# A change to a kernel

A Trainium2 kernel in raw Bass. Each change is traced through the code before it is run; then its result is given, and at the end why.

## The inputs

From the reference program:

~~~python
kernel_name = 'mk_prb_d1_jaxref_r4_63e233'
~~~

The reference program's inputs, by name, type and shape:

~~~text
L0_attn_hidden_states: float32 [8, 1024, 256]
L0_attn_Wq: float32 [256, 256]
L0_attn_Wk: float32 [256, 256]
L0_attn_Wv: float32 [256, 256]
L0_attn_Wo: float32 [256, 256]
L0_ffn_wqkv: float32 [2, 256, 1536]
L0_ffn_q_scale: float32 [2, 64]
L0_ffn_k_scale: float32 [2, 64]
L0_ffn_wo: float32 [2, 512, 256]
L0_ffn_ln_g: float32 [2, 256]
L0_ffn_ln_b: float32 [2, 256]
L0_ffn_w1: float32 [2, 256, 1364]
L0_ffn_b1: float32 [2, 1364]
L0_ffn_w2: float32 [2, 682, 256]
L0_ffn_b2: float32 [2, 256]
~~~

## The kernel

This version passes the check below. Parts that the changes do not touch are left out, as marked.

~~~python
from contextlib import ExitStack
import numpy as np
import concourse.bass as bass
from concourse import mybir
F32 = mybir.dt.float32
BF16 = mybir.dt.bfloat16
ALU = mybir.AluOpType
ACT = mybir.ActivationFunctionType
AX = mybir.AxisListType.X
P = 128
DIM = 256
KC = DIM // P
TILES = 8
SEQ = P * TILES
TH, TD = 16, 16
GROUPS, GH = 4, 4
VP = 32
VALUES = (slice(0, TD), slice(TD, VP))
ONE = (TD, 0)
SLOTS = 6
SW = SLOTS * TD
TEPS = 32 * 1e-12
LAYERS, HEADS, HD = 2, 8, 64
INNER = HEADS * HD
HID = 682
FB = 6
FLAST = HID - (FB - 1) * P
GATE_ROW = 64
HALF = P // 2
BAND = P + HALF
FULL = (FB - 1) * P
ENDS = GATE_ROW + FLAST
UPW = 2 * FULL + ENDS
LN_EPS = 1e-5
Q_SLOTS, K_SLOTS = (0, 0, 0, 1, 1, 2), (0, 1, 2, 0, 1, 0)
STEPS = [[(0, 0, 0)], [(0, 1, 0)], [(1, 0, P), (3, 0, 0)], [(1, 1, 0)], [(2, 0, 2 * P), (6, 1, 0)], [(2, 1, 0)], [(3, 1, 0)], [(4, 1, 0)],
         [(5, 1, P), (7, 1, 0)]]
def taylor_block(nc, B, x, wqk, wv, wo, ident, causal, earlier, eps_rows, keep_rows, later, xn_d, attn_d, parts_d, xnT_d,
                 id_s, ao, rot, qks_s, last_stored):
    with ExitStack() as ctx:
        def sb(name, shape, dt=F32):
            return ctx.enter_context(nc.sbuf_tensor(name, shape, dt))
        def sem(name):
            return ctx.enter_context(nc.semaphore("t_" + name))
        ps = ctx.enter_context(nc.psum_tensor("t_ps", [P, 8, 512], F32))
        RING = 3
        wqk_s = sb("wqk_s", [P, KC, 512])
        wv_s = sb("wv_s", [P, KC, TH * TD])
        wo_s = sb("two_s", [P, GROUPS // 2, DIM])
        causal_s = sb("causal_s", [P, 2 * P])
        earlier_s = sb("earlier_s", [TILES, TILES])
        eps_s = sb("eps_s", [P, 2])
        keep_s = sb("keep_s", [P, 2])
        four_s = sb("four_s", [P, 1])
        mhalf = sb("mhalf", [P, TILES])
        xs = sb("xs", [P, TILES, DIM])
        xn = sb("xn", [P, TILES, DIM])
        xnT = sb("xnT", [P, KC, 1 + SEQ])
        xsum = sb("xsum", [P, KC, TILES])
        st = sb("t_st", [P, TILES, 6])
        mv = sb("t_mv", [P, TILES, 2])
        ve = sb("t_ve", [P, TILES])
        rstd = sb("t_rstd", [P, TILES])
        PARTS = 6
        parts = sb("parts", [P, PARTS, 3, 512], BF16)
        rest = sb("rest", [P, 2, 512])
        vals = sb("vals", [P, TILES, TH, VP])
        qkT = [sb(f"qkT{i}", [SW, 2, GH, SEQ], BF16) for i in range(2)]
        weights = sb("weights", [P, RING * GH, 512])
        bsum = sb("bsum", [TILES, TH, VP])
        before = sb("before", [P, GROUPS, TILES])
        yT = sb("yT", [P, GROUPS, SEQ])
        den = sb("den", [P, SEQ])
        den_flat = sb("den_flat", [P, GH * SEQ // P])
        const_in = sem("const_in")
        later_in = sem("later_in")
        ones_set = sem("ones_set")
        x_in = sem("x_in")
        stored = sem("stored")
        stats = sem("stats")
        var_ready = sem("var_ready")
        rstd_ready = sem("rstd_ready")
        xn_ready = sem("xn_ready")
        xnT_ps = sem("xnT_ps")
        xnT_ready = sem("xnT_ready")
        xnT_stored = sem("xnT_stored")
        v_ps = sem("v_ps")
        v_ready = sem("v_ready")
        qk_ps = sem("qk_ps")
        high = sem("high")
        rest_ready = sem("rest_ready")
        mid = sem("mid")
        low = sem("low")
        parts_out = [sem(f"parts_out{i}") for i in range(2)]
        qkT_in = [sem(f"qkT_in{i}") for i in range(2)]
        xsum_ready = sem("xsum_ready")
        bsum_ps = sem("bsum_ps")
        bsum_ready = sem("bsum_ready")
        before_ps = sem("before_ps")
        before_ready = sem("before_ready")
        score_ps = sem("score_ps")
# ... lines 102 to 119 left out
        CONST_IN = 16 * len(consts)
        NS = len(STEPS)
        BLOCKS = 8
        DIAGONALS = {0: [(0, P)], 2: [(0, 2 * P)], 4: [(0, P), (2 * P, P)], 7: [(0, P)], 8: [(0, 2 * P)]}
        DIAG_STEPS = list(DIAGONALS)
        LAST_STEP = [max(i for i, step in enumerate(STEPS) if any(h == half for j, h, o in step)) for half in range(2)]
        def first_column(j, half):
            return max(0, P * j - 512 * half)
        def unit_bank(n):
            return 2 + 2 * (n % RING)
        def block_bank(m):
            return (4, 5, 2, 3)[m % 4]
        def by_parity(heads, odd):
            return heads.rearrange("p (a o h) d -> p a o h d", o=2, h=GH)[:, :, odd]
        def block_rows(m):
            return m // 2 % 2, m // 4 * P, m % 2 * 512
        block = ctx.enter_context(nc.Block())
        @block.sync
        def _(sp):
            def load(b):
                sp.dma_start(xs[:, :, :], x[b].rearrange("(t p) d -> p t d", p=P)).then_inc(x_in, 16)
            def invert(b, g):
                i, row = b * (GROUPS - 1) + g, ONE[g % 2]
                sp.wait_ge(yT_ready, 2 * (b * GROUPS + g) + 2)
                sp.dma_start(den_flat[:, :], yT[row:P:VP, g, :]).then_inc(den_in, 16)
                sp.wait_ge(den_inverse, i + 1)
                if g >= 1:
                    sp.wait_ge(y_group, i)
                sp.dma_start(den[row:P:VP, :], den_flat[:, :]).then_inc(den_out, 16)
            def store_xn(b):
                sp.wait_ge(xn_ready, b * TILES + TILES)
                sp.dma_start(xn_d[b].rearrange("(t p) d -> p t d", p=P), xn[:, :, :]).then_inc(stored, 16)
            def store_xnT(b):
                sp.wait_ge(xnT_ready, b * TILES + TILES)
                sp.dma_start(xnT_d[b].rearrange("c p t -> p c t"), xnT[:, :, :]).then_inc(xnT_stored, 16)
            def store_attn(b):
                sp.wait_ge(ao_ready, b * TILES + TILES)
                sp.dma_start(attn_d[b].rearrange("(t p) d -> p t d", p=P), ao[:, :, :]).then_inc(stored if b + 1 < B else last_stored, 16)
            def store_parts(b, m):
                a, row, col = block_rows(m)
                if b >= 1 and m in (0, BLOCKS // 2):
                    for i in range(2):
                        sp.wait_ge(qkT_in[i], 16 * 2 * SLOTS * (2 * b))
                sp.wait_ge(low, b * BLOCKS + m + 1)
                sp.dma_start(parts_d[a, :, row:row + P, col:col + 512].rearrange("s r n -> r s n"), parts[:, m % PARTS, :, :])\
                    .then_inc(parts_out[m // (BLOCKS // 2)], 16)
            def load_heads(b, g):
                if g >= 2 or b >= 1:
                    sp.wait_ge(score_ps, (b * GROUPS + g - 1) * 2 * NS)
                sp.wait_ge(parts_out[g // 2], 16 * (BLOCKS // 2) * (b + 1))
                for a, slots in enumerate((Q_SLOTS, K_SLOTS)):
                    for i, part in enumerate(slots):
                        sp.dma_start(qkT[g % 2][i * TD:(i + 1) * TD, a, :, :],
                                     parts_d[a, part, g * GH * TD:(g + 1) * GH * TD, :].rearrange("(h d) n -> d h n", d=TD))\
                            .then_inc(qkT_in[g % 2], 16)
            def heads(b):
                if b == 0:
                    sp.wait_ge(ones_set, 6 + 2 * TH)
                store_xnT(b)
                for m in range(BLOCKS // 2):
                    store_parts(b, m)
                load_heads(b, 0)
                for m in range(BLOCKS // 2, BLOCKS):
                    store_parts(b, m)
                load_heads(b, 1)
            load(0)
            for dst, src in consts:
                sp.dma_start(dst, src).then_inc(const_in, 16)
            store_xn(0)
            load(1)
            heads(0)
            for b in range(B):
                for g in range(GROUPS - 1):
                    if g + 2 < GROUPS:
                        load_heads(b, g + 2)
                    invert(b, g)
                if b + 1 < B:
                    store_xn(b + 1)
                if b + 2 < B:
                    load(b + 2)
                if b + 1 < B:
                    heads(b + 1)
                store_attn(b)
                if b < len(later):
                    sp.dma_start(*later[b]).then_inc(later_in, 16)
            sp.wait_ge(stored, 16 * (2 * B - 1))
            sp.wait_ge(xnT_stored, 16 * B)
        @block.gpsimd
        def _(pool):
            g = nc.gpsimd
            g.memset(mhalf[:, :], -0.5).then_inc(ones_set, 1)
            g.memset(four_s[:, :], 4.0).then_inc(ones_set, 1)
            g.memset(vals[:, :, :, :], 0.0).then_inc(ones_set, 1)
            g.memset(den[:, :], 1.0).then_inc(ones_set, 1)
            g.memset(bsum[:, :, :], 0.0).then_inc(ones_set, 1)
            pool.wait_ge(ones_set, 5)
            for h in range(TH):
                one = ONE[h // GH % 2]
                g.memset(vals[:, :, h, one:one + 1], 1.0).then_inc(ones_set, 1)
                g.memset(bsum[:, h, one:one + 1], float(P)).then_inc(ones_set, 1)
            g.memset(xnT[:, :, 0:1], 0.0).then_inc(ones_set, 1)
            def root(b):
                pool.wait_ge(var_ready, b + 1)
                g.tensor_tensor(rstd[:, :], ve[:, :], mhalf[:, :], ALU.pow).then_inc(rstd_ready, 1)
            def split(b):
                for m in range(BLOCKS):
                    pool.wait_ge(mid, b * BLOCKS + m + 1)
                    g.tensor_tensor(parts[:, m % PARTS, 2, :], rest[:, m % 2, :], parts[:, m % PARTS, 1, :], ALU.subtract).then_inc(low, 1)
            def normalise(b):
                for n in range(GROUPS - 1):
                    pool.wait_ge(spread, 2 * (b * (GROUPS - 1) + n) + 2)
                    g.tensor_tensor(yT[:, n, :], yT[:, n, :], den[:, :], ALU.mult).then_inc(y_group, 1)
                    if n == 1:
                        pool.wait_ge(y_group, b * (GROUPS - 1) + 2)
                        g.tensor_tensor(yT[:, 1, :], yT[:, 0, :], yT[:, 1, :], ALU.add).then_inc(y_pair, 1)
                    if n == 0 and b + 1 < B:
                        root(b + 1)
            root(0)
            split(0)
            for b in range(B):
                normalise(b)
                if b + 1 < B:
                    split(b + 1)
        @block.vector
        def _(dve):
            v = nc.vector
            def tile_stats(b, t):
                if t == 0:
                    dve.wait_ge(x_in, 16 * b + 16)
                v.bn_stats(st[:, t, :], xs[:, t, :]).then_inc(stats, 1)
            def variances(b):
                dve.wait_ge(stats, (TILES + 1) * b + TILES)
                for t in range(TILES):
                    last = v.bn_aggr(mv[:, t, :], st[:, t, :])
                last.then_inc(stats, 1)
                dve.wait_ge(stats, (TILES + 1) * b + TILES + 1)
                v.tensor_scalar_add(ve[:, :], mv[:, :, 1], LN_EPS).then_inc(var_ready, 1)
            def layer_norm(b, t):
                if t == 0:
                    dve.wait_ge(rstd_ready, b + 1)
                    if b >= 1:
                        dve.wait_ge(stored, 16 * (2 * b - 1))
                v.tensor_scalar(xn[:, t, :], xs[:, t, :], mv[:, t, 0:1], rstd[:, t:t + 1],
                                ALU.subtract, ALU.mult).then_inc(xn_ready, 1)
            def invert_den(b, g):
                dve.wait_ge(den_in, 16 * (b * (GROUPS - 1) + g + 1))
                v.reciprocal(den_flat[:, :], den_flat[:, :]).then_inc(den_inverse, 1)
            def spread_den(b, g):
                dve.wait_ge(den_out, 16 * (b * (GROUPS - 1) + g + 1))
                v.stream_shuffle(den[:, :], den[:, :], [ONE[g % 2]] * 32).then_inc(spread, 1)
                dve.wait_ge(spread, 2 * (b * (GROUPS - 1) + g) + 1)
                v.tensor_scalar_mul(den[:, :], den[:, :], keep_s[:, g % 2:g % 2 + 1]).then_inc(spread, 1)
            def normalise(b, t):
                g, cols = GROUPS - 1, slice(t * P, (t + 1) * P)
                i, odd = b * TILES + t, g % 2
                if t == 0:
                    dve.wait_ge(yT_ready, 2 * (b * GROUPS + GROUPS))
                    dve.wait_ge(y_group, b * (GROUPS - 1) + g)
                else:
                    dve.wait_ge(y_tile, i)
                v.stream_shuffle(den[:, cols], yT[:, g, cols], [ONE[odd]] * 32).then_inc(den_ready, 1)
# ... lines 281 to 287 left out
            def subtract_high(b, m):
                dve.wait_ge(high, b * BLOCKS + m + 1)
                if b >= 1 or m >= 2:
                    dve.wait_ge(low, b * BLOCKS + m - 1)
                v.tensor_tensor(rest[:, m % 2, :], ps[:, block_bank(m), :], parts[:, m % PARTS, 0, :], ALU.subtract).then_inc(rest_ready, 1)
# ... lines 293 to 306 left out
            def attention(b, following):
                def add_before(g, half):
                    tiles = slice(half * TILES // 2, (half + 1) * TILES // 2)
                    if g == 0 and half == 0:
                        dve.wait_ge(before_ready, b + 1)
                    dve.wait_ge(pv_done, (b * GROUPS + g) * NS + LAST_STEP[half] + 1)
                    v.tensor_tensor(yT[:, g, half * 512:(half + 1) * 512].rearrange("p (t n) -> p t n", n=P),
                                    ps[:, half, :].rearrange("p (t n) -> p t n", n=P),
                                    before[:, g, tiles].unsqueeze(2).to_broadcast([P, TILES // 2, P]), ALU.add).then_inc(yT_ready, 1)
                def mask_diagonals(g, i):
                    w = GH * (i % RING)
                    dve.wait_ge(squared, ((b * GROUPS + g) * NS + i) * 2 + 2)
                    for o, width in DIAGONALS[i]:
                        a = weights[:, w:w + GH, o:o + width]
                        last = v.scalar_tensor_tensor(a, a, 16.0, causal_s[:, 0:width].unsqueeze(1).to_broadcast([P, GH, width]),
                                                      ALU.add, ALU.mult)
                    last.then_inc(diag, 1)
                for g in range(GROUPS):
                    mask_diagonals(g, 0)
                    if g >= 1:
                        add_before(g - 1, 1)
                    if following is not None and g == 0:
                        for t in range(4):
                            tile_stats(following, t)
                    mask_diagonals(g, 2)
                    if following is not None:
# ... lines 333 to 335 left out
                        if g == 1:
                            variances(following)
                        if g % 2 and b >= len(later):
                            scale_tables((b - len(later)) * 2 + g // 2)
                        if g >= 2:
# ... lines 341 to 343 left out
                    if g >= 1:
                        invert_den(b, g - 1)
                    if following is not None and g >= 2:
                        for t in range(2, 4):
                            layer_norm(following, (g - 2) * TILES // 2 + t)
# ... lines 349 to 354 left out
            def scale_tables(quarter):
                if quarter == 0:
                    dve.wait_ge(later_in, 16 * len(later))
                for t in range(2 * quarter, 2 * quarter + 2):
                    for l in range(LAYERS):
                        v.tensor_tensor(rot[:, t, l].rearrange("p a b d -> p (a b d)"), rot[:, t, l].rearrange("p a b d -> p (a b d)"),
                                        qks_s[:, l].rearrange("p a b d -> p (a b d)"), ALU.mult)
# ... lines 362 to 375 left out
        def _(act):
# ... lines 377 to 379 left out
            def copy_xT(b, t):
                if t == 0 and b >= 1:
                    act.wait_ge(xnT_stored, 16 * b)
                act.wait_ge(xnT_ps, b * TILES + t + 1)
                a.activation(xnT[:, :, 1 + t * P:1 + (t + 1) * P], ps[:, 2 + t % 2, 0:KC * P].rearrange("p (c n) -> p c n", c=KC),
                             ACT.Copy).then_inc(xnT_ready, 1)
            def copy_v(b, t):
                act.wait_ge(v_ps, b * TILES + t + 1)
                for odd in range(2):
                    last = a.activation(by_parity(vals[:, t], odd)[:, :, :, VALUES[odd]],
                                        by_parity(ps[:, 6 + t % 2, 0:TH * TD].rearrange("p (h d) -> p h d", h=TH), odd), ACT.Copy)
                last.then_inc(v_ready, 1)
            def copy_out(b, t):
                if t == 0 and b == B - 1:
                    act.wait_ge(stored, 16 * (2 * b + 1))
                elif t == 0:
                    act.wait_ge(stored, 16 * (2 * b + 2))
                act.wait_ge(ao_ps, b * TILES + t + 1)
                a.activation(ao[:, t, :], ps[:, t % 2, 0:DIM], ACT.Copy).then_inc(ao_ready, 1)
            def copy_high(b, m):
                if m == 0 and b >= 1:
                    for half in parts_out:
                        act.wait_ge(half, 16 * (BLOCKS // 2) * b)
                if m == PARTS:
                    act.wait_ge(parts_out[0], 16 * (BLOCKS // 2) * (b + 1))
                act.wait_ge(qk_ps, b * BLOCKS + m + 1)
                a.activation(parts[:, m % PARTS, 0, :], ps[:, block_bank(m), :], ACT.Copy).then_inc(high, 1)
            def copy_mid(b, m):
                act.wait_ge(rest_ready, b * BLOCKS + m + 1)
                a.activation(parts[:, m % PARTS, 1, :], rest[:, m % 2, :], ACT.Copy).then_inc(mid, 1)
            def copy_sums(b):
                act.wait_ge(bsum_ps, b + 1)
                for odd in range(2):
                    last = a.activation(by_parity(bsum[:, :, :], odd)[:, :, :, VALUES[odd]],
                                        by_parity(ps[0:TILES, 6, 0:TH * TD].rearrange("p (h d) -> p h d", h=TH), odd), ACT.Copy)
                last.then_inc(bsum_ready, 1)
            def copy_before(b):
                if b >= 1:
                    act.wait_ge(yT_ready, 2 * b * GROUPS)
                act.wait_ge(before_ps, b + 1)
                for odd in range(2):
                    last = a.activation(before[:, odd:GROUPS:2, :],
                                        ps[:, 7, 0:GROUPS * TILES].rearrange("p (g t) -> p g t", t=TILES)[:, odd:GROUPS:2, :],
                                        ACT.Identity, bias=eps_s[:, odd:odd + 1])
                last.then_inc(before_ready, 1)
# ... lines 425 to 450 left out
            def attention(b):
                for s in range(GROUPS * NS):
                    i = b * GROUPS * NS + s
                    for pair in range(2):
                        n = 2 * i + pair
                        act.wait_ge(score_ps, n + 1)
                        if i >= RING:
                            act.wait_ge(pv_done, i - RING + 1)
                        w, bank = GH * (s % RING) + 2 * pair, unit_bank(n)
                        a.activation(weights[:, w:w + 2, :], ps[:, bank:bank + 2, :], ACT.Square, bias=four_s[:, :]).then_inc(squared, 1)
            project(0)
            for b in range(B - 1):
# ... lines 463 to 468 left out
        def _(pe):
            mm, tr = nc.tensor.matmul, nc.tensor.transpose
            pe.wait_ge(const_in, CONST_IN)
            def x_T(b, t):
                pe.wait_ge(xn_ready, b * TILES + t + 1)
                if t >= 2:
                    pe.wait_ge(xnT_ready, b * TILES + t - 1)
                for c in range(KC):
                    last = tr(ps[:, 2 + t % 2, c * P:(c + 1) * P], xn[:, t, c * P:(c + 1) * P], id_s[:, :])
                last.then_inc(xnT_ps, 1)
            def values(b, t):
                pe.wait_ge(xnT_ready, b * TILES + t + 1)
                if t >= 2:
                    pe.wait_ge(v_ready, b * TILES + t - 1)
                for c in range(KC):
                    last = mm(ps[:, 6 + t % 2, 0:TH * TD], xnT[:, c, 1 + t * P:1 + (t + 1) * P], wv_s[:, c, :], start=(c == 0), stop=(c == KC - 1))
                last.then_inc(v_ps, 1)
            def heads(b, m):
                a, row, col = block_rows(m)
                f = a * TH * TD + row
                pe.wait_ge(xnT_ready, b * TILES + TILES)
                if m >= 4:
                    pe.wait_ge(rest_ready, b * BLOCKS + m - 3)
                for c in range(KC):
                    last = mm(ps[:, block_bank(m), :], wqk_s[:, c, f:f + P], xnT[:, c, 1 + col:1 + col + 512], start=(c == 0), stop=(c == KC - 1))
                last.then_inc(qk_ps, 1)
            def out_project(b, t):
                if t == 0:
                    pe.wait_ge(y_pair, b + 1)
                pe.wait_ge(y_ready, b * TILES + t + 1)
                if t >= 2:
                    pe.wait_ge(ao_ready, b * TILES + t - 1)
                for n in range(GROUPS // 2):
                    last = mm(ps[:, t % 2, 0:DIM], yT[:, 2 * n + 1, t * P:(t + 1) * P], wo_s[:, n, :], start=(n == 0), stop=(n == GROUPS // 2 - 1))
                last.then_inc(ao_ps, 1)
            def tile_sums(b):
                pe.wait_ge(xsum_ready, b + 1)
                pe.wait_ge(v_ready, b * TILES + TILES)
                for c in range(KC):
                    last = mm(ps[0:TILES, 6, 0:TH * TD], xsum[:, c, :], wv_s[:, c, :], start=(c == 0), stop=(c == KC - 1))
                last.then_inc(bsum_ps, 1)
            def sums_before(b):
                pe.wait_ge(bsum_ready, b + 1)
                for g in range(GROUPS):
                    last = mm(ps[:, 7, g * TILES:(g + 1) * TILES], bsum[:, g * GH:(g + 1) * GH, :].rearrange("p h d -> p (h d)"),
                              earlier_s[:, :], start=True, stop=True)
                last.then_inc(before_ps, 1)
# ... lines 516 to 589 left out
def taylor_constants():
    k = np.arange(P)
    t = np.arange(TILES)
    causal = (k[:, None] <= k[None, :]).astype(np.float32)
    earlier = 16.0 * (t[:, None] < t[None, :])
    one = np.stack([k % VP == row for row in ONE], 1)
    return np.tile(causal, (1, 2)), earlier.astype(np.float32), np.where(one, TEPS, 0.0).astype(np.float32), np.where(one, 0.0, 1.0).astype(np.float32)
def transformer_block(nc, PAIRS, x, xn_d, attn_d, xnT_d, wqkv_s, wo, w1, b1, w2, ln, id_s, rot, masks_s, last_stored, out):
    with ExitStack() as ctx:
        def sb(name, shape, dt=F32):
            return ctx.enter_context(nc.sbuf_tensor(name, shape, dt))
        def sem(name):
            return ctx.enter_context(nc.semaphore("f_" + name))
        def of_thread(name):
            return [[sem(f"{name}{s}{l}") for l in range(LAYERS)] for s in range(2)]
        def of_stream(name):
            return [sem(f"{name}{s}") for s in range(2)]
        ps = ctx.enter_context(nc.psum_tensor("f_ps", [P, 8, 512], F32))
        SCORES = (0, 1, 2, 3)
        XT, HNT, K, V, Q, KT, QT, OT, WO, DOWN = 4, 5, 4, 5, 5, 4, 5, 6, 7, 3
        UP = (6, 7, 4)
# ... lines 611 to 616 left out
        def per_thread(name, shape):
            return [[sb(f"{name}{s}{l}", shape) for l in range(LAYERS)] for s in range(2)]
        def per_stream(name, shape):
            return [sb(f"{name}{s}", shape) for s in range(2)]
# ... lines 621 to 624 left out
        vw = per_thread("vw", [P, 4, INNER])
# ... lines 626 to 641 left out
        pT = sb("pT", [P, HEADS + HEADS // 2, P])
# ... lines 643 to 701 left out
        pT_ready = sem("pT_ready")
# ... lines 703 to 720 left out
        REST_IN = 16 * 3
        EDGES, ZEROED = 1 + 2, 1 + 10 * LAYERS
        STREAMS = range(2)
        PAIRS_OF_HEADS = [(0, 2), (1, 3), (4, 6), (5, 7)]
        MIDDLE, OWN, OLDEST, NEWEST = range(4)
        ROUNDS = PAIRS * TILES
        SLOTS = 4 * ROUNDS
        block = ctx.enter_context(nc.Block())
        AHEAD = 2
        ORDER = [(s, 0, it) for it in range(AHEAD) for s in STREAMS]
# ... lines 731 to 735 left out
        NUMBER = {step: n for n, step in enumerate(ORDER)}
        def step_of(j):
            return (j,) + ORDER[j] if 0 <= j < SLOTS else None
        FIRST_FFN = 3
        def steps_at(j):
            return step_of(j + 1), step_of(j), step_of(j - 1), step_of(j - 2), step_of(j - 3)
        def run(eng, slot):
            for j in range(-1, SLOTS + 3):
                if j == FIRST_FFN:
                    eng.wait_ge(rest_in, REST_IN)
                slot(*steps_at(j))
        def mask_of(it):
            return masks_s[:, min(it % TILES, 1), :]
        def some(count):
            return not isinstance(count, int) or count > 0
        def middle_of(step):
            n, s, l, it = step
            return NUMBER[s, 0, it]
        def chances(h):
            k = h // 2 % 2
            return pr[:, h // 4 * 2 + h % 2, k * BAND:k * BAND + BAND]
        def last_tile(it):
            return isinstance(it, int) and it == ROUNDS - 1
        x_rows, xn_rows, attn_rows, out_rows = [d.rearrange("b t d -> (b t) d") for d in (x, xn_d, attn_d, out)]
        @block.sync
        def _(sp):
            def rows_of(s, it):
                return bass.ds(it * P + s * PAIRS * SEQ, P)
            def load_xn(s, it):
                sp.dma_start(xin[s][:, :], xn_rows[rows_of(s, it), :]).then_inc(xn_in[s], 16)
            def load_hT(s, it):
                t = it % TILES * P
                rows = xnT_d[s * PAIRS + it // TILES]
                sp.dma_start(hT[s][0][:, 0:P], rows[1, :, t:t + P]).then_inc(hT_in[s], 16)
                sp.dma_start(hT[s][0][:, P + 1:2 * P + 1], rows[0, :, t + 1:t + 1 + P]).then_inc(hT_in[s], 16)
            def load_residual(s, it):
                if s == 1 and it == ROUNDS - TILES:
                    sp.wait_ge(last_stored, 16)
                sp.dma_start(xres[s][:, 0, :], x_rows[rows_of(s, it), :]).then_inc(res_in[s], 16)
                sp.dma_start(xres[s][:, 1, :], attn_rows[rows_of(s, it), :]).then_inc(res_in[s], 16)
            def shift(step):
                n, s, l, it = step
                sp.wait_ge(x1_ready, n + 1)
                sp.dma_start(xsh[s][l][1:113, :], x1[s][l][0:112, P:DIM]).then_inc(shifted[s][l], 16)
                sp.dma_start(xsh[s][l][113:P, :], x1[s][l][112:P - 1, P:DIM]).then_inc(shifted[s][l], 16)
            def keep_k(step):
                n, s, l, it = step
                sp.wait_ge(score_ps, 4 * n + 4)
                sp.dma_start(kT[s][l][:, :, 0:P], kT[s][l][:, :, P:2 * P]).then_inc(k_kept[s][l], 16)
            def keep_v(step):
                n, s, l, it = step
                sp.wait_ge(oT_ps, n + 1)
                sp.dma_start(vw[s][l][0:HALF, MIDDLE, :], vw[s][l][HALF:P, OWN, :]).then_inc(v_kept[s][l], 16)
                sp.dma_start(vw[s][l][0:HALF, OLDEST, :], vw[s][l][0:HALF, OWN, :]).then_inc(v_kept[s][l], 16)
                sp.dma_start(vw[s][l][HALF:P, OLDEST, :], vw[s][l][0:HALF, OWN, :]).then_inc(v_kept[s][l], 16)
            def place_v(step):
                n, s, l, it = step
                sp.wait_ge(v_ready, n + 1)
                sp.dma_start(vw[s][l][HALF:P, MIDDLE, :], vw[s][l][0:HALF, OWN, :]).then_inc(v_placed[s][l], 16)
                sp.dma_start(vw[s][l][0:HALF, NEWEST, :], vw[s][l][HALF:P, OWN, :]).then_inc(v_placed[s][l], 16)
            def carry(step):
                n, s, l, it = step
                begins = (it % TILES + 1) // TILES
                sp.wait_ge(hn_ready, n + 1)
                sp.sem_inc(passed_sp, 1)
                sp.dma_start(xsh[s][l][0:1, :], x1[s][l][P - 1:P, bass.ds(begins * P + P, P)]).then_inc(carried[s][l], 16)
            def store(step):
                n, s, l, it = step
                sp.wait_ge(x2_ready, n + 1)
                sp.dma_start(out_rows[rows_of(s, it), :], yout[s][:, :]).then_inc(y_out[s], 16)
# ... lines 806 to 843 left out
        def _(pool):
# ... lines 845 to 850 left out
            for l in range(LAYERS):
                for s in STREAMS:
                    g.memset(kT[s][l][:, :, 0:P], 0.0).then_inc(zeroed, 1)
                    g.memset(vw[s][l][0:HALF, MIDDLE, :], 0.0).then_inc(zeroed, 1)
                    g.memset(vw[s][l][:, OLDEST, :], 0.0).then_inc(zeroed, 1)
                    g.memset(x1[s][l][:, DIM:], 0.0).then_inc(zeroed, 1)
                    g.memset(xsh[s][l][0:1, :], 0.0).then_inc(zeroed, 1)
            g.memset(act_u[:, FB - 1, :], 1.0).then_inc(zeroed, 1)
            pool.wait_ge(edges_zero, EDGES)
            def ln_root(step):
                n, s, l, it = step
                pool.wait_ge(var_ready, n + 1)
                g.tensor_tensor(rstd[:, :], ve[:, :], mhalf[:, 0:1], ALU.pow).then_inc(rstd_ready, 1)
            def turn(step, a, ready, rotated, done):
                n, s, l, it = step
                heads = slice(a * HEADS, a * HEADS + HEADS)
                pool.wait_ge(ready, n + 1)
                if some(n):
                    pool.wait_ge(rotated, n)
                pool.sem_inc(passed_pool, 1)
                for half in range(2):
                    f, z = slice(half * 32, half * 32 + 32), slice(32 - half * 32, 64 - half * 32)
                    sines = rot[:, bass.ds(it % TILES, 1), l, 1, a, f].to_broadcast([P, HEADS, 32])
                    g.tensor_tensor(turned[:, heads, f], qk[:, heads, z], sines, ALU.mult).then_inc(done, 1)
            def norm_k(step):
                n, s, l, it = step
                if some(n):
                    pool.wait_ge(k_unit, n)
                pool.wait_ge(ssqk_ready, n + 1)
                g.tensor_tensor(rnorm[:, HEADS:], ssq[:, HEADS:], mhalf[:, HEADS:], ALU.pow).then_inc(knorm_ready, 1)
            def norm_q(step):
                n, s, l, it = step
                if some(n):
                    pool.wait_ge(exped, 4 * n)
                pool.wait_ge(ssqq_ready, n + 1)
                g.tensor_tensor(rnorm[:, :HEADS], ssq[:, :HEADS], mhalf[:, :HEADS], ALU.pow).then_inc(qnorm_ready, 1)
            def residual(step):
                n, s, l, it = step
                pool.wait_ge(res_in[s], 32 * it + 32)
                g.tensor_tensor(xres[s][:, 0, :], xres[s][:, 0, :], xres[s][:, 1, :], ALU.add).then_inc(xb_ready[s], 1)
                pool.wait_ge(xb_ready[s], 2 * it + 1)
                pool.wait_ge(x1_ready, n + 1)
                g.tensor_tensor(xb[s][:, :], xres[s][:, 0, :], x1[s][l][:, 0:DIM], ALU.add).then_inc(xb_ready[s], 1)
            def slot(nxt, cur, att, nrm, ffn):
                if cur:
                    turn(cur, 1, k_ready, k_rotated, k_turned)
                    turn(cur, 0, q_ready, q_rotated, q_turned)
                    norm_k(cur)
                    norm_q(cur)
                if nrm:
                    ln_root(nrm)
                if nrm and nrm[2] == 1:
                    residual(nrm)
            run(pool, slot)
        @block.vector
        def _(dve):
            v = nc.vector
            def cosines(step, a, ready, done):
                n, s, l, it = step
                heads = slice(a * HEADS, a * HEADS + HEADS)
                dve.wait_ge(ready, n + 1)
                dve.sem_inc(passed_dve, 1)
                table = rot[:, bass.ds(it % TILES, 1), l, 0, a, :].to_broadcast([P, HEADS, HD])
                v.tensor_tensor(cosine[:, heads, :], qk[:, heads, :], table, ALU.mult).then_inc(done, 1)
            def squares(step, a, sq_ready, normed, summed, done):
                n, s, l, it = step
                heads = slice(a * HEADS, a * HEADS + HEADS)
                if some(n):
                    dve.wait_ge(normed, n)
                dve.wait_ge(sq_ready, n + 1)
                v.reduce_sum(ssq[:, heads], sq[:, heads, :], AX).then_inc(summed, 1)
                dve.wait_ge(summed, n + 1)
                v.tensor_scalar_max(ssq[:, heads], ssq[:, heads], 1e-24).then_inc(done, 1)
            def rotate(step, a, cosd, turned_by, done):
                n, s, l, it = step
                heads = slice(a * HEADS, a * HEADS + HEADS)
                dve.wait_ge(cosd, n + 1)
                dve.wait_ge(turned_by, 2 * n + 2)
                v.tensor_tensor(qk[:, heads, :], cosine[:, heads, :], turned[:, heads, :], ALU.add).then_inc(done, 1)
            def unit_k(step):
                n, s, l, it = step
                dve.wait_ge(k_rotated, n + 1)
                dve.wait_ge(knorm_ready, n + 1)
                v.tensor_tensor(qk[:, HEADS:, :], qk[:, HEADS:, :], rnorm[:, HEADS:].unsqueeze(2).to_broadcast([P, HEADS, HD]),
                                ALU.mult).then_inc(k_unit, 1)
            def mask_scores(step, p):
                n, s, l, it = step
                heads = PAIRS_OF_HEADS[p]
                both_heads = slice(heads[0], heads[1] + 1, 2)
                dve.wait_ge(score_ps, 4 * n + p + 1)
                dve.sem_inc(passed_dve, 1)
                for k, h in enumerate(heads):
                    last = v.tensor_tensor_reduce(out=chances(h), in0=ps[:, SCORES[p], k * 256:k * 256 + BAND],
                                                  in1=mask_of(it)[:, HALF - k * HALF:HALF - k * HALF + BAND],
                                                  scale=1.0, scalar=-3.0e38, op0=ALU.add, op1=ALU.max, accum_out=nmax[:, h:h + 1])
                last.then_inc(masked, 1)
# ... lines 947 to 951 left out
            def normalise(step, q):
                n, s, l, it = step
                four = slice(4 * q, 4 * q + 4)
                dve.wait_ge(exped, 4 * n + 2 * q + 2)
                v.reciprocal(rsum[:, four], psum[:, four]).then_inc(rsum_ready, 1)
                dve.wait_ge(rsum_ready, 2 * n + q + 1)
                for h in range(4 * q, 4 * q + 4):
                    last = v.tensor_scalar_mul(chances(h), chances(h), rsum[:, h:h + 1])
                    if h % 2:
                        last.then_inc(prob, 1)
            def add_attention(step):
                n, s, l, it = step
                xprev = xin[s][:, :] if l == 0 else xmid[s][:, it % 2, :]
                if l == 0:
                    dve.wait_ge(xn_in[s], 16 * it + 16)
                if some(it):
                    dve.wait_ge(carried[s][l], 16 * it)
                dve.wait_ge(wo_ps, n + 1)
                v.tensor_tensor(x1[s][l][:, 0:DIM], ps[:, WO, 0:DIM], xprev, ALU.add).then_inc(x1_ready, 1)
# ... lines 971 to 983 left out
            def layer_norm(step):
                n, s, l, it = step
                dve.wait_ge(rstd_ready, n + 1)
                v.tensor_scalar(hn[:, 0:P], x1[s][l][:, 0:P], mv[:, 0:1], rstd[:, :], ALU.subtract, ALU.mult)
                v.tensor_scalar(hn[:, P:DIM], xsh[s][l][:, :], mv[:, 0:1], rstd[:, :], ALU.subtract, ALU.mult).then_inc(hn_ready, 1)
            def copy_hnT(step):
                n, s, l, it = step
                if n == 0:
                    dve.wait_ge(ln_in, 16)
                dve.wait_ge(hnT_ps, n + 1)
                for c in range(KC):
                    last = v.tensor_scalar(hnT[:, c, :], ps[:, HNT, c * P:(c + 1) * P], ln_s[:, l, 0, c:c + 1], ln_s[:, l, 1, c:c + 1],
                                           ALU.mult, ALU.add)
                last.then_inc(hnT_ready, 1)
            def gated(step):
                n, s, l, it = step
                for j in range(FB):
                    rows = P if j < FB - 1 else FLAST
                    if j % 2 == 0:
                        dve.wait_ge(gate_ready, 3 * n + j // 2 + 1)
                    v.scalar_tensor_tensor(act_u[0:rows, j, :], ps[0:rows, UP[j // 2], (j % 2) * 256:(j % 2) * 256 + P],
                                           b1_s[0:rows, l, 0, j:j + 1], act_u[0:rows, j, :], ALU.add, ALU.mult).then_inc(u_ready, 1)
            def add_ffn(step):
                n, s, l, it = step
                if l == 0:
                    dve.wait_ge(down_ps, n + 1)
                    v.tensor_tensor(xmid[s][:, it % 2, :], ps[:, DOWN, 0:DIM], x1[s][l][:, 0:DIM], ALU.add).then_inc(x2_ready, 1)
                else:
                    if some(it):
                        dve.wait_ge(y_out[s], 16 * it)
                    dve.wait_ge(xb_ready[s], 2 * it + 2)
                    dve.wait_ge(down_ps, n + 1)
                    v.tensor_tensor(yout[s][:, :], ps[:, DOWN, 0:DIM], xb[s][:, :], ALU.add).then_inc(x2_ready, 1)
# ... lines 1017 to 1048 left out
        def _(act):
            a = nc.scalar
            act.wait_ge(edges_zero, EDGES)
            def copy_hT(step):
                n, s, l, it = step
                if l == 0:
                    return
                a.activation(hT[s][l][:, 0:1], hT[s][l][:, P:P + 1], ACT.Copy, scale=mask_of(it)[:, 2 * P:2 * P + 1]).then_inc(edge[s][l], 1)
                act.wait_ge(edge[s][l], it + 1)
                act.wait_ge(xT_ps, 2 * it + s + 1)
                a.activation(hT[s][l][:, 1:1 + 2 * P], ps[:, XT, 0:2 * P], ACT.Copy).then_inc(hT_ready, 1)
            def copy_part(step, i, b, part_ps, ready):
                n, s, l, it = step
                act.wait_ge(part_ps, n + 1)
                a.activation(qk[:, i * HEADS:i * HEADS + HEADS, :].rearrange("p h d -> p (h d)"), ps[:, b, :], ACT.Copy).then_inc(ready, 1)
            def square(step, i, ready, summed, done):
                n, s, l, it = step
                heads = slice(i * HEADS, i * HEADS + HEADS)
                if some(n):
                    act.wait_ge(summed, n)
                act.wait_ge(ready, n + 1)
                a.activation(sq[:, heads, :], qk[:, heads, :], ACT.Square).then_inc(done, 1)
            def copy_v(step):
                n, s, l, it = step
                if some(it):
                    act.wait_ge(v_kept[s][l], 48 * it)
                act.wait_ge(v_ps, n + 1)
                a.activation(vw[s][l][:, OWN, :], ps[:, V, :], ACT.Copy).then_inc(v_ready, 1)
            def copy_kT(step):
                n, s, l, it = step
                if some(it):
                    act.wait_ge(k_kept[s][l], 16 * it)
                act.wait_ge(kT_ps, n + 1)
                a.activation(kT[s][l][:, :, P:2 * P], ps[:, KT, :].rearrange("p (c n) -> p c n", n=P), ACT.Copy).then_inc(kT_ready, 1)
            def copy_qT(step):
                n, s, l, it = step
                act.wait_ge(qT_ps, n + 1)
                a.activation(qT[:, :, :], ps[:, QT, :].rearrange("p (c n) -> p c n", n=P), ACT.Copy).then_inc(qT_ready, 1)
            def exps(step, p):
                n, s, l, it = step
                act.wait_ge(nmax_ready, 4 * n + p + 1)
                for h in PAIRS_OF_HEADS[p]:
                    last = a.activation(chances(h), chances(h), ACT.Exp, bias=nmax[:, h:h + 1], scale=rnorm[:, h:h + 1],
                                        accum_out=psum[:, h:h + 1])
                last.then_inc(exped, 1)
            def copy_pT(step):
                n, s, l, it = step
                for i in range(3):
                    act.wait_ge(pT_ps, 3 * n + i + 1)
                    a.activation(pT[:, 4 * i:4 * i + 4, :].rearrange("p a n -> p (a n)"), ps[:, i, :], ACT.Copy).then_inc(pT_ready, 1)
            def copy_oT(step):
                n, s, l, it = step
                act.wait_ge(oT_ps, n + 1)
                a.activation(oT[:, :, :].rearrange("p (z y) n -> p y z n", y=2),
                             ps[:, OT:OT + 2, 0:2 * P].rearrange("p y (z n) -> p y z n", n=P), ACT.Copy).then_inc(oT_ready, 1)
            def gelus(step):
# ... lines 1105 to 1107 left out
                for j in range(FB):
                    if j % 2 == 0:
                        act.wait_ge(up_ps, 3 * n + j // 2 + 1)
                    if j < FB - 1:
                        last = a.activation(act_u[:, j, :], ps[:, UP[j // 2], (j % 2) * 256 + P:(j % 2) * 256 + 2 * P], ACT.Gelu,
                                            bias=b1_s[:, l, 1, j:j + 1])
                    else:
                        last = a.activation(act_u[0:FLAST, j, :], ps[GATE_ROW:GATE_ROW + FLAST, UP[j // 2], 256:256 + P], ACT.Gelu,
                                            bias=b1_s[GATE_ROW:GATE_ROW + FLAST, l, 1, j:j + 1])
# ... lines 1117 to 1146 left out
        def _(pe):
            mm, tr = nc.tensor.matmul, nc.tensor.transpose
            def x_T(step):
                n, s, l, it = step
                if l == 0:
                    return
                pe.wait_ge(x2_ready, middle_of(step) + 1)
                tr(ps[:, XT, 0:P], xmid[s][:, it % 2, P:DIM], id_s[:, :])
                tr(ps[:, XT, P:2 * P], xmid[s][:, it % 2, 0:P], id_s[:, :]).then_inc(xT_ps, 1)
            def project(step, i, b, done):
                n, s, l, it = step
                if l == 0:
                    pe.wait_ge(hT_in[s], 32 * it + 32)
                    if n:
                        pe.wait_ge(kT_ready, n)
                        pe.wait_ge(qT_ready, n)
                else:
                    pe.wait_ge(hT_ready, 2 * it + s + 1)
                for c in range(KC):
                    rows = hT[s][l][:, 0:P] if c else hT[s][l][:, P + 1:2 * P + 1]
                    last = mm(ps[:, b, :], rows, wqkv_s[:, l, c, i * INNER:(i + 1) * INNER], start=(c == 0), stop=(c == KC - 1))
                last.then_inc(done, 1)
            def heads_T(step, i, b, done):
                for h in range(0, HEADS, 2):
                    last = tr(ps[:, b, h // 2 * P:(h // 2 + 1) * P],
                              qk[:, i * HEADS + h:i * HEADS + h + 2, :].rearrange("p h d -> p (h d)"), id_s[:, :])
                last.then_inc(done, 1)
            def scores(step, att, ffn, p):
                n, s, l, it = step
                if p == 0 and n == 0:
                    pe.wait_ge(zeroed, ZEROED)
                if p == 0:
                    pe.wait_ge(kT_ready, n + 1)
                    pe.wait_ge(qT_ready, n + 1)
                if p == 0 and not att and some(n):
                    pe.wait_ge(pT_ready, 3 * n)
                if p == 2 and ffn:
                    pe.wait_ge(x2_ready, ffn[0] + 1)
                for k in range(2):
                    middle, corner = k * 256 + k * HALF, k * 256 + (1 - k) * P
                    for q in (p, p + 1):
                        h = PAIRS_OF_HEADS[q][k]
                        r = slice(h % 2 * HD, h % 2 * HD + HD)
                        for half in range(2):
                            rows = slice(half * HALF, half * HALF + HALF)
                            mm(ps[rows, SCORES[q], middle:middle + P], qT[r, h // 2, rows], kT[s][l][r, h // 2, HALF:HALF + P],
                               start=True, stop=True)
                    for q in (p, p + 1):
                        h = PAIRS_OF_HEADS[q][k]
                        r = slice(h % 2 * HD, h % 2 * HD + HD)
                        for half in range(2):
                            rows = slice(half * HALF, half * HALF + HALF)
                            last = mm(ps[rows, SCORES[q], corner:corner + HALF], qT[r, h // 2, rows],
                                      kT[s][l][r, h // 2, half * BAND:half * BAND + HALF], start=True, stop=True)
                        if k == 1:
                            last.then_inc(score_ps, 1)
            def prob_T(step):
                n, s, l, it = step
                pe.wait_ge(masked, 4 * n + 4)
                for h in range(HEADS):
                    if h % 2 == 0:
                        pe.wait_ge(prob, 4 * n + h // 2 + 1)
                    last = tr(ps[:, h // 4, (h % 4) * P:(h % 4 + 1) * P], pr[:, h // 4 * 2 + h % 2, h // 2 % 2 * 2 * P:h // 2 % 2 * 2 * P + P], id_s[:, :])
                    if h % 4 == 3:
                        last.then_inc(pT_ps, 1)
                for p in range(HEADS // 2):
                    last = tr(ps[:, 2, p * P:(p + 1) * P], pr[:, p, P:2 * P], id_s[:, :])
                last.then_inc(pT_ps, 1)
            def attend(step):
                n, s, l, it = step
                pe.wait_ge(v_ready, n + 1)
                pe.wait_ge(v_placed[s][l], 32 * it + 32)
                def place_of(h):
                    return slice(h % 2 * HD, h % 2 * HD + HD), OT + h // 2 % 2, h // 4 * P
                for h in range(HEADS):
                    if h in (0, 2):
                        pe.wait_ge(pT_ready, 3 * n + h // 2 + 1)
                    part, bank, c = place_of(h)
                    mm(ps[part, bank, c:c + P], vw[s][l][:, MIDDLE, h * HD:(h + 1) * HD], pT[:, h, :], start=(h < 4), stop=False,
                       skip_group_check=True)
                pe.wait_ge(pT_ready, 3 * n + 3)
                for four in range(2):
                    for half in range(2):
                        for k in range(4):
                            h = 4 * four + (0, 2, 1, 3)[k]
                            part, bank, c = place_of(h)
                            r = slice(h // 2 % 2 * HALF, h // 2 % 2 * HALF + HALF)
                            vals = OLDEST if half == 0 else NEWEST if h // 2 % 2 == 0 else OWN
                            last = mm(ps[part, bank, c + half * HALF:c + half * HALF + HALF], vw[s][l][r, vals, h * HD:(h + 1) * HD],
                                      pT[r, HEADS + 2 * four + h % 2, half * HALF:half * HALF + HALF], start=False, stop=(half == 1),
                                      skip_group_check=True)
                last.then_inc(oT_ps, 1)
            def out_project(step):
                n, s, l, it = step
                if n == 0:
                    pe.wait_ge(wo_in, 16)
                pe.wait_ge(oT_ready, n + 1)
                for c in range(INNER // P):
                    last = mm(ps[:, WO, 0:DIM], oT[:, c, :], wo_s[:, l, c, :], start=(c == 0), stop=(c == INNER // P - 1))
                last.then_inc(wo_ps, 1)
            def hn_T(step):
                n, s, l, it = step
                pe.wait_ge(hn_ready, n + 1)
                for c in range(KC):
                    last = tr(ps[:, HNT, c * P:(c + 1) * P], hn[:, c * P:(c + 1) * P], id_s[:, :])
                last.then_inc(hnT_ps, 1)
            def up(step, cur, nrm):
                n, s, l, it = step
                pe.wait_ge(hnT_ready, n + 1)
                if some(n):
                    pe.wait_ge(x2_ready, n)
                for j in range(FB - 1):
                    if j == 2 and nrm:
                        pe.wait_ge(x1_ready, nrm[0] + 1)
                    if j == 4 and cur:
                        pe.wait_ge(k_ready, cur[0] + 1)
                    for half in range(2):
                        o = (j % 2) * 256 + half * P
                        for c in range(KC):
                            last = mm(ps[:, UP[j // 2], o:o + P], w1_s[:, l, c, half * FULL + j * P:half * FULL + j * P + P], hnT[:, c, :],
                                      start=(c == 0), stop=(c == KC - 1))
                    if j % 2:
                        last.then_inc(up_ps, 1)
                for c in range(KC):
                    last = mm(ps[0:ENDS, UP[2], 256:256 + P], w1_s[:, l, c, 2 * FULL:UPW], hnT[:, c, :], start=(c == 0), stop=(c == KC - 1))
                last.then_inc(up_ps, 1)
            def down(step):
                n, s, l, it = step
                for j in range(FB):
                    pe.wait_ge(u_ready, n * FB + max(j + 1, 2))
                    last = mm(ps[:, DOWN, 0:DIM], act_u[:, j, :], w2_s[:, l, j, :], start=(j == 0), stop=(j == FB - 1))
                last.then_inc(down_ps, 1)
            def slot(nxt, cur, att, nrm, ffn):
# ... lines 1280 to 1299 left out
                if att:
                    if nrm and not ffn:
                        pe.wait_ge(x1_ready, nrm[0] + 1)
                    attend(att)
# ... lines 1304 to 1313 left out
def transformer_constants():
    half = np.arange(0, HD, 2, dtype=np.float32)
    inv_freq = (1.0 / np.float32(10000.0) ** (half / np.float32(HD))).astype(np.float32)
    t = np.arange(SEQ, dtype=np.float32)
    freqs = np.concatenate([t[:, None] * inv_freq] * 2, 1)
    base = (half + np.float32(0.4 * HD)) / np.float32(1.4 * HD)
    power = (t - SEQ // 2) / np.float32(P // 2)
    scale = np.concatenate([base[None, :] ** power[:, None]] * 2, 1).astype(np.float32)
    cos, sin = np.cos(freqs), np.sin(freqs)
    sign = np.where(np.arange(HD) < HD // 2, -1.0, 1.0).astype(np.float32)
    tab = np.stack([np.stack([8 * cos * scale, cos / scale]), np.stack([8 * sign * sin * scale, sign * sin / scale])])
    tab = tab.reshape(2, 2, TILES, P, HD).transpose(3, 2, 0, 1, 4).astype(np.float32)
    i, c = np.arange(P)[:, None], np.arange(2 * P)[None, :]
    corner = np.where(i < HALF, c % BAND - P, c % BAND + HALF)
    j = np.where((c >= HALF) & (c < BAND), c - P, corner)
    masks = np.zeros((P, 2, 2 * P + 1), np.float32)
    masks[:, :, :2 * P] = np.where((i < j) | (i > j + P), -3e38, 0.0)[:, None, :]
# ... lines 1331 to 1333 left out
def program(nc, B, d, xn_d, attn_d, parts_d, xnT_d, out):
    with ExitStack() as ctx:
        wqkv_s = ctx.enter_context(nc.sbuf_tensor("wqkv_s", [P, LAYERS, KC, 3 * INNER], F32))
        id_s = ctx.enter_context(nc.sbuf_tensor("id_s", [P, P], F32))
        ao = ctx.enter_context(nc.sbuf_tensor("ao", [P, TILES, DIM], F32))
        rot = ctx.enter_context(nc.sbuf_tensor("rot", [P, TILES, LAYERS, 2, 2, HD], F32))
        qks_s = ctx.enter_context(nc.sbuf_tensor("qks_s", [P, LAYERS, 2, 2, HD], F32))
        masks_s = ctx.enter_context(nc.sbuf_tensor("masks_s", [P, 2, 2 * P + 1], F32))
        last_stored = ctx.enter_context(nc.semaphore("last_stored"))
# ... lines 1343 to 1348 left out
def chunked(w):
    return w.reshape(-1, P, w.shape[-1]).transpose(1, 0, 2)
def kernel(**inputs):
# ... lines 1352 to 1355 left out
    B = x.shape[0]
    f = {k[len("L0_ffn_"):]: v for k, v in a.items() if k.startswith("L0_ffn_")}
    two = a["L0_attn_Wo"].T.reshape(GROUPS // 2, 2, GH, TD, DIM).transpose(0, 2, 1, 3, 4)
# ... lines 1359 to 1370 left out
    scales = np.stack([f["q_scale"], f["k_scale"]], 1)
    scales = np.stack([scales, np.roll(scales, HD // 2, -1)], 1)
    arrays = {
        "x": x,
# ... lines 1375 to 1390 left out
    arrays = {f"{k}_dram": np.ascontiguousarray(v) for k, v in arrays.items()}
    nc = _bacc.Bacc("TRN2", target_bir_lowering=False, num_devices=1)
    d = {k[:-5]: nc.dram_tensor(k, v.shape, mybir.dt.from_np(v.dtype), kind="ExternalInput").ap() for k, v in arrays.items()}
    out = nc.dram_tensor("out_dram", x.shape, F32, kind="ExternalOutput").ap()
    xn_d = nc.dram_tensor("xn_dram", x.shape, F32).ap()
    attn_d = nc.dram_tensor("attn_dram", x.shape, F32).ap()
    parts_d = nc.dram_tensor("parts_dram", (2, 3, TH * TD, SEQ), BF16).ap()
    xnT_d = nc.dram_tensor("xnT_dram", (B, KC, P, 1 + SEQ), F32).ap()
# ... lines 1399 to 1401 left out
~~~

## The check

Each version is built for the chip and then run in the instruction-level simulator with its race detector on. The run must end, and the outputs must be finite and agree with the reference within bounds. A version can fail by a data race, a semaphore race, a deadlock, NaN or inf, wrong values, a read of memory that it has not written, or a refusal by the build. The simulator fills memory that was never written with NaN and refuses most reads of bytes that still belong to an earlier tile.

## Change 1, to the kernel above

~~~diff
--- before.py
+++ after.py
@@ -1218,12 +1218,16 @@
                 pe.wait_ge(v_placed[s][l], 32 * it + 32)
                 def place_of(h):
                     return slice(h % 2 * HD, h % 2 * HD + HD), OT + h // 2 % 2, h // 4 * P
-                for h in range(HEADS):
-                    if h in (0, 2):
-                        pe.wait_ge(pT_ready, 3 * n + h // 2 + 1)
-                    part, bank, c = place_of(h)
-                    mm(ps[part, bank, c:c + P], vw[s][l][:, MIDDLE, h * HD:(h + 1) * HD], pT[:, h, :], start=(h < 4), stop=False,
-                       skip_group_check=True)
+                for four in range(2):
+                    pe.wait_ge(pT_ready, 3 * n + four + 1)
+                    for other in range(2):
+                        for k in range(4):
+                            h = 4 * four + (0, 2, 1, 3)[k]
+                            part, bank, c = place_of(h)
+                            turned_round = h // 2 % 2 != other
+                            r = slice(HALF, P) if turned_round else slice(0, HALF)
+                            mm(ps[part, bank, c:c + P], vw[s][l][r, MIDDLE, h * HD:(h + 1) * HD], pT[r, h, :],
+                               start=(four == 0 and other == 0), stop=False, skip_group_check=True)
                 pe.wait_ge(pT_ready, 3 * n + 3)
                 for four in range(2):
                     for half in range(2):
~~~

### Trace

1. The single hunk is in `attend`. The old loop issued eight matmuls, one per head, over all 128 rows of `vw[s][l][:, MIDDLE, ...]` and `pT[:, h, :]`, with `start=(h < 4)`. The new loop issues sixteen matmuls over 64 rows each. They are indexed by `four`, `other` and `k`, with head order 0, 2, 1, 3, and `r` is `0:64` or `64:128`. Output slices, banks 6 and 7 (`OT + h // 2 % 2`) and columns stay. The `pT_ready` waits move from heads 0 and 2 to the start of each `four`. No semaphore increment changes.

2. Head placement: `place_of` gives h=0 partitions 0:64, bank 6, column 0. h=1 gets 64:128, bank 6, column 0. h=2 gets 0:64, bank 7, column 0, and h=3 gets 64:128, bank 7, column 0. Heads 4 to 7 repeat this at column 128. Each output is 64 by 128 fp32, so columns 0:256 of each bank are used and nothing exceeds a bank.

3. Is the contraction still complete? For h=0, `turned_round` is false at `other=0`, giving rows 0:64, and true at `other=1`, giving 64:128. For h=2 the order is reversed: 64:128, then 0:64. h=1 follows h=0, h=3 follows h=2, and heads 4 to 7 repeat the pattern. Every head receives both halves exactly once, so the sum is the old one apart from fp32 rounding.

4. Do the start flags protect the accumulation? `start=(four == 0 and other == 0)` is true for h=0, 2, 1, 3. These clear bank 6 quadrants 0-1, bank 7 quadrants 0-1, bank 6 quadrants 2-3 and bank 7 quadrants 2-3. Each region is cleared once, before its `other=1` addition. With `four=1` the bits at columns 128:256 are clear, so `other=0` overwrites and `other=1` adds. The corner matmuls keep `start=False` and add. If the writes land one after another, the values are right.

5. Are the operands legal? `vw` and `pT` both take partitions from the same `r`, starting at 0 or 64, and outputs start at 0 or 64. The stationary operand is 64 by 64 and the moving one 64 by 128. These are row tiles 0 and 64 combined with column tiles 0 and 64. Both tensors are fp32, as before.

6. Does splitting the waits expose `pT`? `copy_pT` copy i=0 writes `pT[:, 0:4, :]` and raises the count to 3n+1; copy i=1 writes entries 4:8 and raises it to 3n+2. `four=0` reads heads 0 to 3 after 3n+1, and `four=1` reads 4 to 7 after 3n+2. At n=0 these are 1 and 2; at n=5 they are 16 and 17. At the last step, `SLOTS - 1`, the formula is unchanged. The read itself is covered.

7. Heads 2 and 3 formerly waited for 3n+2 and now enter bank 7 after 3n+1. Could another reader of bank 7 still be active? `add_attention` reads `WO`, bank 7, for the preceding step. When `nrm and not ffn`, the printed slot waits `x1_ready, nrm[0] + 1`; with an ffn step, `up` has the same wait at `j == 2`. The slot's placement of `up`, `prob_T` and `down` is left out, so their full order is not established. The printed waits give no new failure here, since copy 1 follows copy 0 directly on ACT.

8. Are the middle value rows written? Before `attend` come `v_ready, n + 1` and `v_placed[s][l], 32 * it + 32`. The latter covers `place_v`, which writes `vw[HALF:P, MIDDLE]`. Rows 0:64 come from `g.memset(vw[s][l][0:HALF, MIDDLE, :], 0.0)` on the first tile, covered by `zeroed` in `scores`. Later they come from `keep_v`, which `copy_v` awaits with `48 * it` before it raises `v_ready`. Both halves are ready.

9. What can now run together on TensorE? The first eight instructions, as (head, row tile, column tile, bank), are: (0, 0, 0, 6), (2, 64, 0, 7), (1, 0, 64, 6), (3, 64, 64, 7), (0, 64, 0, 6), (2, 0, 0, 7), (1, 64, 64, 6), (3, 0, 64, 7). All K=64 matmuls occupy only half the rows, so matmuls from different row tiles may overlap in the array.

10. The fifth instruction writes bank 6 from row tile 64. The third writes bank 6 from row tile 0, and the first writes exactly the same `ps[0:64, 6, 0:128]` from row tile 0. No semaphore wait stands anywhere among the eight. The Trainium skill's PSUM page says different row tiles cannot access one PSUM bank at the same time, that software must synchronise them, and that two such writes into one bank and quadrant raise a collision, at four or more fp32 columns per matmul. Here there are 128 columns.

11. Does in-order issue close it? The TensorE page says matmuls start and end in program order, yet describes matmuls of different row groups running concurrently with starts about 4 ns apart. Ordered starts and ends therefore do not keep the first and fifth apart. The intervening matmuls belong to tiles other than the first's and may overlap it as well. A possible delay from fp32 or from loading weights is timing, not an ordering edge.

12. Do the later boundaries have the same shape? Instruction 7 is h=1, row tile 64, bank 6. `four=1` begins with h=4, row tile 0, bank 6, and `pT_ready` between them speaks of ACT's copies, not of TensorE's last writes. Within `four=1`, h=4 and h=6 swap row tiles again. At the end h=7 writes bank 7 from row tile 0, and the corner h=2 writes bank 7 from row tile 64; the `3 * n + 3` wait is again only on ACT.

13. Did the old code contain the same pair? In the corner loop `r` uses `h // 2 % 2`, the same expression that picks the bank, so row tile 0 always goes to bank 6 and row tile 64 to bank 7. In `scores`, heads 0, 2 go to bank 0 from rows 0:64 and heads 1, 3 to bank 1 from rows 64:128. The old middle matmuls used all rows, so they could not run beside another tile. The mixture of row tiles in one bank is new.

14. Weighing: arithmetic, start bits, data readiness and operand shapes all close. What stays open is the pair of writes to bank 6, and likewise to bank 7, from row tiles 0 and 64 with no wait between them. It recurs in every step from n=0. A race detector that follows the row-tile rule should report it on the first `attend`. The remaining doubt is whether the detector regards TensorE queue order as sufficient, in which case the version would pass. The forecast is a PSUM bank conflict.

Verdict before the run: it fails with a data race (chance of passing: 30 in 100).

### Result

The version failed with a data race.

~~~text
PsumBankConflict: PSUM bank conflict (core 0): PE WRITE(f_ps) and the earlier PE WRITE(f_ps) both use PSUM bank 6, partitions 0-31, and nothing orders them: the earlier instruction is PE instruction #3705 and engine PE is only synchronized with PE instructions through #3688. PSUM collision: two Tensor Engine matmuls from different row tiles (stationary operands at SBUF partitions 0 and 64, tiling mode 64x64) write the same PSUM bank quadrant (partitions 0-63 and 0-63) without ordering. The PE array runs different row tiles of one tiling mode concurrently; on trn2 this is NRT error 1004 (PSUM_COLLISION) at 4 or more fp32 columns per matmul and silently wrong sums at 1-2 columns.
Prior Instruction I-34154 :  PE Matmult wait:S[f_pT_ready]>=1 out=[dt.float32@f_ps_set+3072:[[4096, 64], [1, 128]]] in=[dt.float32@pT_set:[[1536, 64], [1, 128]], dt.float32@vw00_set:[[2048, 64], [1, 64]]] start_tensor_calc=True stop_tensor_calc=False tile_size=(64, 64) tile_position=(0, 0) 
Current Instruction I-34158 :  PE Matmult out=[dt.float32@f_ps_set+3072:[[4096, 64], [1, 128]]] in=[dt.float32@pT_set+98304:[[1536, 64], [1, 128]], dt.float32@vw00_set+131072:[[2048, 64], [1, 64]]] start_tensor_calc=False stop_tensor_calc=False tile_size=(64, 64) tile_position=(64, 0) 
~~~

## Trying a fix

Step 10 found this pair. I-34154 is head 0 at `other=0`, tile_position (0, 0); I-34158 is head 0 at `other=1`, (64, 0). PE #3705 lies beyond the synchronised #3688. Running both `other=1` groups first leaves one boundary to order, since `other=0` shares the corner loop's mapping.

~~~diff
--- before.py
+++ after.py
@@ -701,4 +701,5 @@
         pT_ps = sem("pT_ps")
         pT_ready = sem("pT_ready")
+        turned_ps = sem("turned_ps")
         oT_ps = sem("oT_ps")
         oT_ready = sem("oT_ready")
@@ -1219,7 +1220,11 @@
                 def place_of(h):
                     return slice(h % 2 * HD, h % 2 * HD + HD), OT + h // 2 % 2, h // 4 * P
-                for four in range(2):
-                    pe.wait_ge(pT_ready, 3 * n + four + 1)
-                    for other in range(2):
+                for other in (1, 0):
+                    if other == 0:
+                        last.then_inc(turned_ps, 1)
+                        pe.wait_ge(turned_ps, n + 1)
+                    for four in range(2):
+                        if other == 1:
+                            pe.wait_ge(pT_ready, 3 * n + four + 1)
                         for k in range(4):
                             h = 4 * four + (0, 2, 1, 3)[k]
@@ -1227,6 +1232,6 @@
                             turned_round = h // 2 % 2 != other
                             r = slice(HALF, P) if turned_round else slice(0, HALF)
-                            mm(ps[part, bank, c:c + P], vw[s][l][r, MIDDLE, h * HD:(h + 1) * HD], pT[r, h, :],
-                               start=(four == 0 and other == 0), stop=False, skip_group_check=True)
+                            last = mm(ps[part, bank, c:c + P], vw[s][l][r, MIDDLE, h * HD:(h + 1) * HD], pT[r, h, :],
+                                      start=(four == 0 and other == 1), stop=False, skip_group_check=True)
                 pe.wait_ge(pT_ready, 3 * n + 3)
                 for four in range(2):
~~~

Row tile 64 fills bank 6 and row tile 0 bank 7 for all heads; the eighth matmul raises `turned_ps` to n+1, and only then do the tiles swap. The corner loop keeps that second mapping. Start flags now clear on the first writes, and the later halves add. Risks are one more semaphore in an unseen total, and bank 7 entered after 3n+1, whose unseen readers the first fault may have hidden. Both look small. Chance of passing: 87 in 100.

The patched version passed the check.

The run confirms that one wait between the two mappings satisfies the check; the patched version was not run on a chip. The patch cures the fault and keeps all sixteen 64-row matmuls. It also adds order: the `other=0` halves of heads 0 to 3 now also follow count 3n+2 and the eighth matmul. That bank 7 may be entered after 3n+1 rests on left-out lines; the run reported nothing there.

## Why change 1 failed

The deciding rule is on the Trainium skill's PSUM page and in the message: different row tiles of one tiling mode run concurrently, and software must order their writes to a PSUM bank quadrant. Program order of starts and ends does not. Before the change, each middle matmul used all 128 rows, and the 64-row corner matmuls wrote bank 6 only from row tile 0 and bank 7 only from row tile 64.

A chip can meet this fault: the skill page records measured error 1004 at four or more fp32 columns, and there are 128 here. This kernel on a chip: not run.

The trace in hindsight. Steps 9 to 11 decided it. Step 12 chose pairs that share a bank but no quadrant. "Instruction 7 is h=1, row tile 64, bank 6" against h=4 joins partitions 64:128 with 0:64, and "h=7 writes bank 7 from row tile 0" against corner h=2 does the same. The same-quadrant pairs at those boundaries include instruction 5 (h=0) with h=4, h=4 from row tile 64 with corner h=0, h=6 with corner h=2, and h=7 with corner h=3. The patched version orders all four pairs, or keeps them on one row tile, with its single wait. The vendor's bank-wide wording covers the trace's pairs; the measured rule and the message speak of a bank quadrant. The result settles step 14's doubt: queue order is not accepted. Step 13 goes too far with "they could not run beside another tile": the old middle matmuls of heads 0 and 1 used column tiles 0 and 64, and different column tiles may run together. Using all rows excludes a second row tile beside them in the same columns. Step 7 left part of the order open, because lines of `slot` are left out. That copy 1 follows copy 0 on ACT is printed in `copy_pT`, but it orders no VectorE read of bank 7. The trace named no second fault, and the run of the patched version showed none.

To carry over. When matmuls use fewer than all the rows of the array, list row tile, bank and output partitions per instruction, and look for an order through a wait or an explicit drain between writes from different row tiles of one tiling mode to the same bank quadrant, whether or not their columns overlap. TensorE program order does not supply it.
